# A change to a kernel

A Trainium2 kernel in raw Bass. Each change is traced through the code before it is run; then its result is given, and at the end why.

## The inputs

From the reference program:

~~~python
kernel_name = 'mk_xattn_ffn_d1_seqx_r4_89e812'
~~~

The reference program's inputs, by name, type and shape:

~~~text
x: float32 [4, 512, 512]
ctx_512: float32 [4, 512, 128]
L0_xattn_Wq: float32 [128, 128]
L0_xattn_Wk: float32 [128, 128]
L0_xattn_gamma_raw: float32 []
L0_ffn_router_w: float32 [512, 32]
L0_ffn_router_bias: float32 [32]
L0_ffn_w_gate: float32 [32, 512, 256]
L0_ffn_w_up: float32 [32, 512, 256]
L0_ffn_w_down: float32 [32, 256, 512]
L0_ffn_sw_gate: float32 [512, 512]
L0_ffn_sw_up: float32 [512, 512]
L0_ffn_sw_down: float32 [512, 512]
~~~

## The kernel

This version passes the check below. Parts that the changes do not touch are left out, as marked.

~~~python
from contextlib import ExitStack
import numpy as np
import concourse.bass as bass
from concourse import mybir
F32 = mybir.dt.float32
F16 = mybir.dt.float16
ALU = mybir.AluOpType
I32 = mybir.dt.int32
ACT = mybir.ActivationFunctionType
AX = mybir.AxisListType
P = 128
HEADS = 4
# ... lines 13 to 22 left out
class Chain:
    def __init__(self, engine, sem, base=0):
        self.engine, self.sem, self.base, self.n = engine, sem, base, 0
    def done(self, instruction):
        self.n += 1
        instruction.then_inc(self.sem, 1)
    def settle(self):
        self.engine.wait_ge(self.sem, self.base + self.n)
    def step(self, instruction):
        self.done(instruction)
        self.settle()
def xattn_moe_kernel(nc, x, ctx_in, Wq, Wk, gamma_raw, router_w, router_bias, w_gate, w_up, w_down,
                     sw_gate, sw_up, sw_down, out):
    B, N, H = x.shape
# ... lines 37 to 39 left out
    RT = N // P
    KC = H // P
    IC = I // P
    TT = B * RT
    SH = SI // I
    EG = E // GROUPS
    KEEP = max(1, int(N * TOP_K_RATIO))
    LEAST = TT * TOP_EXPERTS
    PLAIN = LEAST + E // 4 + 2
    SKIP = 8
    LAST_SKIP = PLAIN + (LEAST + E - 1 - PLAIN) // SKIP * SKIP
    NT = LAST_SKIP + SKIP + 2
    XG = 4
    YS = 4
    assert PLAIN % XG == SKIP % XG + 2
# ... lines 55 to 62 left out
    assert D == P and N == 512 and H == 512 and IC == 2
    with ExitStack() as stack:
        def sb(name, shape, dt=F32):
            return stack.enter_context(nc.sbuf_tensor(name, shape, dt))
        def sem(name):
            return stack.enter_context(nc.semaphore(name))
        bank = [stack.enter_context(nc.psum_tensor(f"bank{i}", [P, 512], F32)) for i in range(8)]
        xT16 = sb("xT16", [P, 2, KC, TT * P], F16)
        route = sb("route", [P, TT, E])
        acc = sb("acc", [P, TT, H])
        before = sb("before", [P, P])
        ones = sb("ones", [P, P])
        slot_base = sb("slot_base", [P, E], I32)
        slot_basef = sb("slot_basef", [P, E])
        row_id = sb("row_id", [P, TT], I32)
        row_idf = sb("row_idf", [P, TT])
        trash = sb("trash", [P, 1], I32)
        trashf = sb("trashf", [P, 1])
        tile_no = sb("tile_no", [P, NT], I32)
        tile_nof = sb("tile_nof", [P, NT])
        j_of = sb("j_of", [P, 1], I32)
        j_off = sb("j_off", [P, 1])
        expand = sb("expand", [E, TT * E])
        chosen = sb("chosen", [P, TT, E])
# ... lines 87 to 93 stand in the diff
            "wT_ready wT_copied ctxT_ready hT_ready qk_ready qk_copied sim_ready sim_copied gamma_ready "
# ... lines 95 to 106 stand in the diff
        def gu_slot(n, part, piece):
            if isinstance(n, int):
                return gu16[:, n % WS, part, 2 * piece:2 * piece + 2, :].rearrange("p k n -> p (k n)")
            return gu16[:, bass.ds(n % WS, 1), part, 2 * piece:2 * piece + 2, :].rearrange("p a k n -> p (a k n)")
        def dn_slot(n, part):
            if isinstance(n, int):
# ... lines 113 to 115 left out
        def stage_gu(n, piece):
            if isinstance(n, int):
# ... lines 118 to 120 left out
        def stage_dn(n):
            if isinstance(n, int):
                return (stage["first_dn"][:, :, :] if n == 0 else stage["dn"][:, n % 2]).rearrange("p k h -> p (k h)")
            return stage["dn"][:, bass.ds(n % 2, 1)].rearrange("p s k h -> p (s k h)")
        def load(sp, n, parity, g, u, d):
            done = n * (16 * PIECES) - 16 * PIECES
            if not (isinstance(n, int) and n < 3):
                sp.wait_ge(S["weights_low"], done)
            if not (isinstance(n, int) and n < 2):
                sp.wait_ge(S["weights_loaded"], done)
            gu, dn = (stage["first_gu"], stage["first_dn"]) if isinstance(n, int) and n == 0 else (stage["gu"][:, parity], stage["dn"][:, parity])
            arrived = S["first_loaded"] if isinstance(n, int) and n == 0 else S["weights_loaded"]
            sp.dma_start(gu[:, :, 0, :], g.rearrange("(k p) i -> p k i", p=P)).then_inc(arrived, 16)
            sp.dma_start(gu[:, :, 1, :], u.rearrange("(k p) i -> p k i", p=P)).then_inc(arrived, 16)
            sp.dma_start(dn[:, :, :], d.rearrange("(k p) h -> p k h", p=P)).then_inc(arrived, 16)
        def convert_high(act, n):
            if isinstance(n, int) and n == 0:
# ... lines 138 to 143 left out
        def convert_low(dve, n):
            for piece in range(2):
                dve.wait_ge(S["weights_high"], PIECES * n + (piece + 1))
                nc.vector.scalar_tensor_tensor(gu_slot(n, 1, piece), stage_gu(n, piece), W_SCALE, gu_slot(n, 0, piece),
                                               ALU.mult, ALU.subtract).then_inc(S["weights_low"], 16)
            dve.wait_ge(S["weights_high"], PIECES * n + PIECES)
            nc.vector.scalar_tensor_tensor(dn_slot(n, 1), stage_dn(n), W_SCALE, dn_slot(n, 0),
                                           ALU.mult, ALU.subtract).then_inc(S["weights_low"], 16)
        phase = stack.enter_context(ExitStack())
        def sb(name, shape, dt=F32):
            return phase.enter_context(nc.sbuf_tensor(name, shape, dt))
        stage["first_gu"] = sb("first_gu", [P, KC, 2, I])
        stage["first_dn"] = sb("first_dn", [P, IC, H])
        zeros = sb("zeros", [P, H])
        w_qk = sb("w_qk", [P, 2, D])
        w_qkT = sb("w_qkT", [P, 2, D])
        gcol = sb("gcol", [P, 4])
        rw = sb("rw", [P, KC, E])
# ... lines 162 to 168 stand in the diff
        sim = sb("sim", [P, RT, N])
        adj = sb("adj", [P, RT, N])
        under = tmp = sb("under", [P, RT, N])
        xT32 = under[:, :, :].rearrange("p i (k t) -> p i k t", k=KC)
# ... lines 173 to 178 stand in the diff
        ve = sb("ve", [P, 2, RT])
        sd = sb("sd", [P, 2, RT])
# ... lines 181 to 183 left out
        coefA = sb("coefA", [P, RT])
        coefB = sb("coefB", [P, RT])
# ... lines 186 to 196 left out
        one_to_8i = sb("one_to_8i", [P, 8], I32)
# ... lines 198 to 201 left out
        missed_i = sb("missed_i", [1, 1], I32)
# ... lines 203 to 216 left out
        wsel = sb("wsel", [P, RT, E])
        wsum = sb("wsum", [P, RT])
# ... lines 219 to 226 stand in the diff
                for i, w in enumerate((Wq, Wk)):
                    sp.dma_start(w_qk[:, i, :], w).then_inc(S["small_loaded"], 16)
# ... lines 229 to 236 stand in the diff
                for b in range(B):
                    if b >= 1:
                        sp.wait_ge(S["ctxT_ready"], b)
                    sp.dma_start(ctx_sb[:, :, :], ctx_in[b].rearrange("(i p) d -> p i d", p=P)).then_inc(S["ctx_loaded"], 16)
                    if b >= 1:
                        sp.wait_ge(S["base_ready"], b * RT)
                    sp.dma_start(x_sb[:, :, :], x[b].rearrange("(i p) h -> p i h", p=P)).then_inc(S["x_loaded"], 16)
                    if b >= 1:
                        store_rows(sp, b - 1)
                load(sp, 0, 0, sw_gate[:, 0:I], sw_up[:, 0:I], sw_down[0:I, :])
                store_rows(sp, B - 1)
                sp.wait_ge(S["rows_stored"], 16 * (B + 1))
                sp.wait_ge(S["zeroed"], 16 * 3)
            @block.gpsimd
            def _(pool):
                nc.gpsimd.memset(ident[:, :], 0.0).then_inc(S["ident_zero"], 1)
                pool.wait_ge(S["ident_zero"], 1)
# ... lines 254 to 259 stand in the diff
                ch = Chain(pool, S["const_step"])
                ch.done(nc.gpsimd.memset(ones[:, :], 1.0))
                ch.done(nc.gpsimd.memset(before[:, :], 1.0))
                ch.done(nc.gpsimd.memset(expand[:, :], 1.0))
                ch.done(nc.gpsimd.iota(slot_base[:, :], [[TT * P, E]], base=1, channel_multiplier=0))
                ch.done(nc.gpsimd.iota(row_id[:, :], [[P, TT]], base=1, channel_multiplier=1))
                ch.done(nc.gpsimd.iota(trash[:, :], [[0, 1]], base=TT * P + 1, channel_multiplier=1))
                ch.done(nc.gpsimd.iota(tile_no[:, :], [[1, NT]], base=0, channel_multiplier=0))
                ch.done(nc.gpsimd.iota(j_of[:, :], [[0, 1]], base=0, channel_multiplier=1))
                ch.settle()
                ch.done(nc.gpsimd.affine_select(out=before[:, :], in_=before[:, :], compare_op=ALU.is_ge, fill=0.0, base=-1,
                                         pattern=[[1, P]], channel_multiplier=-1))
                ch.step(nc.gpsimd.affine_select(out=expand[:, :], in_=expand[:, :], compare_op=ALU.is_ge, fill=0.0, base=0,
                                         pattern=[[1, TT * E]], channel_multiplier=-TT))
                nc.gpsimd.affine_select(out=expand[:, :], in_=expand[:, :], compare_op=ALU.is_ge, fill=0.0, base=TT - 1,
                                 pattern=[[-1, TT * E]], channel_multiplier=TT).then_inc(S["pool_consts"], 1)
# ... lines 276 to 286 stand in the diff
                pe.wait_ge(S["small_loaded"], 5 * 16)
                for i in range(2):
                    nc.tensor.transpose(bank[1][:, i * D:(i + 1) * D], w_qk[:, i, :], ident[:, :]).then_inc(S["wT_ready"], 1)
                pe.wait_ge(S["wT_copied"], 1)
                def queries_keys(b):
                    pe.wait_ge(S["ctx_loaded"], b * 16 + 16)
                    for i in range(RT):
                        t = nc.tensor.transpose(bank[0][:, i * P:(i + 1) * P], ctx_sb[:, i, :], ident[:, :])
                    t.then_inc(S["ctxT_ready"], 1)
                    pe.wait_ge(S["hT_ready"], b + 1)
                    if b >= 2:
                        pe.wait_ge(S["xT32_ready"], RT * (b - 1))
                    for i in range(2):
                        nc.tensor.matmul(bank[1 + i][:, :], w_qkT[:, i, :], hT[:, :], start=True, stop=True).then_inc(S["qk_ready"], 1)
                def similarities(b):
                    pe.wait_ge(S["qk_copied"], 2 * b + 2)
                    for i in range(RT):
                        if b >= 1:
                            pe.wait_ge(S["adjT_used"], RT * (b - 1) + i + 1)
# ... lines 306 to 312 stand in the diff
                    pe.wait_ge(S["few_ready"], b + 1)
                    nc.tensor.matmul(bank[7][0:1, P:P + RT], ones_col[:, :], few[:, :], start=True, stop=True).then_inc(S["few_summed"], 1)
                    pe.wait_ge(S["sim_copied"], RT * b + RT)
                    pe.wait_ge(S["adj_ready"], RT * b + RT)
                    for i in range(RT):
                        for j in range(RT):
                            t = nc.tensor.transpose(bank[3 + i][:, j * P:(j + 1) * P], adj[:, j, i * P:(i + 1) * P], ident[:, :])
# ... lines 320 to 322 left out
                    pe.wait_ge(S["xn_ready"], b + 1)
                    for i in range(RT):
                        if i >= 2:
                            pe.wait_ge(S["xT32_ready"], RT * b + i - 1)
                        for k in range(KC):
                            t = nc.tensor.transpose(bank[1 + i % 2][:, k * P:(k + 1) * P], xn[:, i, k * P:(k + 1) * P], ident[:, :])
                        t.then_inc(S["xnT_ready"], 1)
                    if b >= 1:
                        pe.wait_ge(S["scores_ready"], b)
                    for i in range(RT):
                        pe.wait_ge(S["xT32_ready"], RT * b + i + 1)
                        for k in range(KC):
                            t = nc.tensor.matmul(bank[7][:, i * E:(i + 1) * E], xT32[:, i, k, :], rw[:, k, :],
                                                 start=(k == 0), stop=(k == KC - 1))
                    t.then_inc(S["logits_ready"], 1)
            @block.scalar
            def _(act):
                act.wait_ge(S["small_loaded"], 5 * 16)
                nc.scalar.activation(gcol[:, 1:2], gcol[:, 0:1], ACT.Sigmoid).then_inc(S["gamma_ready"], 1)
# ... lines 342 to 344 left out
                def queries_keys(b):
                    act.wait_ge(S["ctxT_ready"], b + 1)
                    nc.scalar.copy(hT[:, :], bank[0][:, :]).then_inc(S["hT_ready"], 1)
                    for i, t in enumerate((qT, kT)):
                        act.wait_ge(S["qk_ready"], 2 * b + i + 1)
                        nc.scalar.copy(t[:, :], bank[1 + i][:, :]).then_inc(S["qk_copied"], 1)
# ... lines 351 to 364 left out
                for b in range(B):
# ... lines 366 to 373 left out
                    else:
                        convert_high(act, 0)
# ... lines 376 to 381 stand in the diff
                    act.wait_ge(S["logits_ready"], b + 1)
                    nc.scalar.activation(scores[:, :, :], bank[7][:, 0:RT * E].rearrange("p (i e) -> p i e", e=E),
                                         ACT.Sigmoid).then_inc(S["scores_ready"], 1)
# ... lines 385 to 387 left out
            def _(dve):
                dve.wait_ge(S["wT_ready"], 2)
                nc.vector.tensor_copy(w_qkT[:, :, :], bank[1][:, 0:2 * D].rearrange("p (a d) -> p a d", a=2)).then_inc(S["wT_copied"], 1)
                dve.wait_ge(S["gamma_ready"], 1)
# ... lines 392 to 398 stand in the diff
                    v.tensor_scalar(ve[:, :, :], mv[:, :, :, 1], EPS, None, ALU.add).then_inc(S["var_ready"], 1)
                def inverse_std(nth):
# ... lines 401 to 403 left out
                    ch.step(v.tensor_tensor(nt[:, :], rs[:, :], rs[:, :], ALU.mult))
                    ch.step(v.tensor_tensor(nt2[:, :], nt[:, :], ve[:, 0, :], ALU.mult))
                    ch.step(v.tensor_scalar(nt[:, :], nt2[:, :], -0.5, 1.5, ALU.mult, ALU.add))
                    ch.step(v.tensor_tensor(rs[:, :], rs[:, :], nt[:, :], ALU.mult))
                def x_stats(b, tiles):
                    dve.wait_ge(S["x_loaded"], b * 16 + 16)
                    for i in tiles:
                        ch.done(v.bn_stats(x_st6[:, i, :], x_sb[:, i, :]))
# ... lines 412 to 421 left out
                def coefficients(b):
                    inverse_std(2 * b + 1)
                    ch.step(v.tensor_scalar(nt[:, :], rs[:, :], gcol[:, 2:3], None, ALU.mult))
                    ch.done(v.tensor_scalar(coefA[:, :], nt[:, :], 1.0, None, ALU.add))
                    v.scalar_tensor_tensor(coefB[:, :], nt[:, :], -1.0, mv[:, 0, :, 0], ALU.mult, ALU.mult).then_inc(S["coef_ready"], 1)
                def first_guess(b):
                    ch.done(v.tensor_scalar(slope[:, 0:DVE_TILES], sd[:, 1, 0:DVE_TILES], 1.0 / (N * DENSITY), None, ALU.mult))
                    ch.done(v.tensor_scalar(slope[:, DVE_TILES:], sd[:, 1, DVE_TILES:], -0.5 / (N * DENSITY), None, ALU.mult))
                    v.scalar_tensor_tensor(mid[:, :], sd[:, 1, :], QUANTILE, mv[:, 1, :, 0], ALU.mult, ALU.add).then_inc(S["mid_ready"], 1)
                    dve.wait_ge(S["mid_ready"], b * (STEPS + 1) + 1)
                def batch(b):
                    own, acts = slice(0, DVE_TILES), slice(DVE_TILES, RT)
                    for k in range(STEPS):
                        for i in range(DVE_TILES):
                            ch.done(v.tensor_scalar(junk[:, i, :], sim[:, i, :], mid[:, i:i + 1], 0.0, ALU.is_ge, ALU.add,
                                                    accum_out=cnt[:, i:i + 1]))
                        ch.settle()
                        ch.done(v.scalar_tensor_tensor(dlt[:, own], cnt[:, own], -WANTED, slope[:, own], ALU.add, ALU.mult))
                        dve.wait_ge(S["act_counted"], (b * STEPS + k + 1) * (RT - DVE_TILES))
                        ch.step(v.scalar_tensor_tensor(dlt[:, acts], act_cnt[:, acts], 2 * WANTED - N, slope[:, acts], ALU.add, ALU.mult))
                        v.scalar_tensor_tensor(mid[:, :], dlt[:, :], DAMPING[k], mid[:, :], ALU.mult, ALU.add).then_inc(S["mid_ready"], 1)
# ... lines 443 to 447 left out
                    for i in range(RT):
                        ch.done(v.scalar_tensor_tensor(under[:, i, :], junk[:, i, :], LOWEST, sim[:, i, :], ALU.mult, ALU.add))
# ... lines 450 to 452 left out
                    ch.step(v.tensor_scalar(rank[:, :], cnt[:, :], -1.0, float(KEEP), ALU.mult, ALU.add))
                    ch.step(v.tensor_tensor(at_rank[:, :, :], one_to_8[:, :].unsqueeze(1).to_broadcast([P, RT, 8]),
                                            rank[:, :].unsqueeze(2).to_broadcast([P, RT, 8]), ALU.is_equal))
                    v.tensor_reduce(few[:, :], at_rank[:, :, :], AX.X, ALU.add).then_inc(S["few_ready"], 1)
                    ch.step(v.tensor_tensor(top8[:, :, :], top8[:, :, :], at_rank[:, :, :], ALU.mult))
                    ch.step(v.tensor_reduce(lo[:, :], top8[:, :, :], AX.X, ALU.add))
                    dve.wait_ge(S["few_summed"], b + 1)
                    ch.step(v.tensor_reduce(missed[:, :], bank[7][0:1, P:P + RT], AX.X, ALU.add))
                    ch.step(v.tensor_scalar(missed_i[:, :], missed[:, :], -1.0, float(N), ALU.mult, ALU.add))
                    if b + 1 < B:
                        x_stats(b + 1, range(0, RT // 2))
                    with dve.If(dve.value_load(missed_i[0:1, 0:1], min_val=0, max_val=N) > 0):
# ... lines 465 to 467 left out
                        own.step(v.tensor_tensor(rng[:, :], mx[:, :], lo[:, :], ALU.subtract))
                        own.step(v.tensor_scalar(rng[:, :], rng[:, :], 0.5, None, ALU.mult))
                        per = RT + 4
                        with dve.Fori(0, BISECTIONS) as it:
                            inner = Chain(dve, S[f"fallback{b}"], it * per + own.n)
                            inner.step(v.tensor_tensor(mid[:, :], lo[:, :], rng[:, :], ALU.add))
                            for i in range(RT):
                                inner.done(v.tensor_scalar(junk[:, i, :], sim[:, i, :], mid[:, i:i + 1], 0.0, ALU.is_ge, ALU.add,
                                                           accum_out=cnt[:, i:i + 1]))
                            inner.settle()
                            inner.step(v.scalar_tensor_tensor(dlt[:, :], cnt[:, :], KEEP - 0.5, rng[:, :], ALU.is_ge, ALU.mult))
                            inner.done(v.tensor_tensor(lo[:, :], lo[:, :], dlt[:, :], ALU.add))
                            inner.step(v.tensor_scalar(rng[:, :], rng[:, :], 0.5, None, ALU.mult))
                            assert inner.n == per
                    dve.wait_ge(S["sig_ready"], b + 1)
                    for i in range(RT):
                        v.scalar_tensor_tensor(adj[:, i, :], sim[:, i, :], lo[:, i:i + 1], adj[:, i, :],
                                               ALU.is_ge, ALU.mult).then_inc(S["adj_ready"], 1)
# ... lines 486 to 489 left out
                    for i in range(RT):
                        dve.wait_ge(S["adjT_ready"], RT * b + i + 1)
# ... lines 492 to 498 stand in the diff
                    ch.settle()
                    for i in range(RT):
                        ch.done(v.bn_aggr(mv[:, 0, i, :], st6[:, i, :]))
                    ch.settle()
# ... lines 503 to 509 stand in the diff
                        if i < RT - 1:
                            ch.done(t)
                    t.then_inc(S["xn_ready"], 1)
                    dve.wait_ge(S["xn_ready"], b + 1)
                    if b + 1 < B:
                        x_variances(b + 1)
                    def low_part(i):
                        dve.wait_ge(S["xhi_ready"], RT * b + i + 1)
                        v.tensor_tensor(xT16[:, 1, :, columns(b, i)], xT32[:, i, :, :], xT16[:, 0, :, columns(b, i)],
                                        ALU.subtract).then_inc(S["xlo_ready"], 1)
                    for i in range(RT):
                        dve.wait_ge(S["xnT_ready"], RT * b + i + 1)
                        v.tensor_copy(xT32[:, i, :, :], bank[1 + i % 2][:, :].rearrange("p (k t) -> p k t", k=KC)).then_inc(S["xT32_ready"], 1)
# ... lines 523 to 530 left out
                    dve.wait_ge(S["scores_ready"], b + 1)
                    ch.step(v.tensor_tensor(sg[:, :, :], scores[:, :, :], bias[:, :].unsqueeze(1).to_broadcast([P, RT, E]), ALU.add))
# ... lines 533 to 541 left out
                    ch.step(v.tensor_tensor(gs[:, :, 0:GROUPS], t1[:, :, :], t2[:, :, :], ALU.add))
# ... lines 543 to 550 left out
                    for i in range(RT):
                        ch.done(v.tensor_tensor(masked[:, i, :].rearrange("p (g c) -> p g c", c=EG), sg[:, i, :].rearrange("p (g c) -> p g c", c=EG),
                                                gkeep[:, i, :].unsqueeze(2).to_broadcast([P, GROUPS, EG]), ALU.mult))
# ... lines 554 to 561 left out
                    ch.step(v.scalar_tensor_tensor(wsel[:, :, :], etaken[:, :, :], LOWEST / 2, scores[:, :, :], ALU.is_le, ALU.mult))
                    ch.step(v.tensor_reduce(wsum[:, :], wsel[:, :, :], AX.X, ALU.add))
                    ch.step(v.reciprocal(wsum[:, :], wsum[:, :]))
                    for i in range(RT):
                        t = v.tensor_scalar(route[:, b * RT + i, :], wsel[:, i, :], wsum[:, i:i + 1], ROUTED_SCALE, ALU.mult, ALU.mult)
                        if i < RT - 1:
                            ch.done(t)
                    t.then_inc(S["routed"], 1)
# ... lines 570 to 575 left out
        phase.close()
        stage["gu"] = sb("stage_gu", [P, 2, KC, 2, I])
        stage["dn"] = sb("stage_dn", [P, 2, IC, H])
# ... lines 579 to 586 stand in the diff
        key8 = sb("key8", [P, TT, TOP_EXPERTS])
        key8i = sb("key8i", [P, TT, TOP_EXPERTS], I32)
        match = sb("match", [P, RT, TOP_EXPERTS, E])
# ... lines 590 to 592 left out
        n_i = sb("n_i", [E, 1], I32)
        n_t = sb("n_t", [E, 1], I32)
# ... lines 595 to 598 left out
        onehot = sb("onehot", [P, QC, NT])
        steps = sb("steps", [E, 2, NT])
        pad = sb("pad", [P, NT])
        ids = sb("ids", [P, NT])
        ids_i = sb("ids_i", [P, NT], I32)
        wts = sb("wts", [P, NT])
        tile_info = sb("tile_info", [1, 4, NT], I32)
# ... lines 606 to 613 stand in the diff
        calls = [{OPEN[h] - 1: h + 1} for h in range(SH)]
        for more in range(1, AHEAD):
            OPEN[-1] += 2
            calls[-1][OPEN[-1] - 1] = SH + more
        SN = SH * TT
        def info_of(engine, what, t):
            at = tile_info[0:1, what, t:t + 1] if isinstance(t, int) else tile_info[0:1, what, bass.ds(t, 1)]
            return engine.value_load(at, min_val=0, max_val=(E - 1, 1, 1, 16 * NT)[what])
        def three(out_ap, stationary, moving, chunks):
            parts = [(0, 0), (0, 1), (1, 0)]
            for c in range(chunks):
                for a, w in parts:
                    last = nc.tensor.matmul(out_ap, stationary(a, c), moving(w, c), start=(c == 0 and (a, w) == parts[0]),
                                            stop=(c == chunks - 1 and (a, w) == parts[-1]))
            return last
        with nc.Block() as block:
            @block.sync
            def _(sp):
                for h in range(1, SH):
                    c = slice(h * I, (h + 1) * I)
                    load(sp, h, h % 2, sw_gate[:, c], sw_up[:, c], sw_down[c, :])
                for e in range(AHEAD):
                    load(sp, SH + e, (SH + e) % 2, w_gate[e], w_up[e], w_down[e])
                with sp.Fori(0, TT) as g:
                    sp.wait_ge(S["added"], g + ((SH - 1) * TT + 1))
                    sp.dma_start(out[bass.ds(g * P, P), :], acc[:, bass.ds(g, 1), :].rearrange("p a h -> p (a h)")).then_inc(S["out_stored"], 16)
                with sp.Fori(AHEAD, E - 1, 2) as e:
                    for i in range(2):
                        load(sp, e + (i + SH), (AHEAD + SH + i) % 2,
                             *(w[i:][bass.ds(e, 1)].rearrange("a k n -> (a k) n") for w in (w_gate, w_up, w_down)))
            @block.gpsimd
            def _(pool):
# ... lines 646 to 654 left out
                g_.dma_start(tab[:, :, :, :].rearrange("p c s a -> p c (s a)"), table.rearrange("(c p s) a -> p c (s a)", p=P, s=P)).then_inc(S["table_loaded"], 16)
                pool.wait_ge(S["tables_ready"], 1)
                pool.wait_ge(S["rows_stored"], 16 * (B + 1))
# ... lines 658 to 664 stand in the diff
                    if t > YS:
                        pool.wait_ge(S[f"rows_added{(t - 1) % YS}"], info_of(pool, 3, t))
                        pool.sem_inc(S["rows_apart"], 1)
                    elif t >= 1:
                        pool.wait_ge(S[f"rows_added{(t - 1) % YS}"], 16)
                    if t >= 2:
                        pool.wait_ge(S[f"rows_added{(t - 2) % YS}"], (t - 2) // YS * 16 + 16)
                    pool.wait_ge(S["y_ready"], t + 1)
                    g_.indirect_dma_start(out, bass.IndirectOffsetOnAxis(ap=ids_i[:, t:t + 1], axis=0), y[:, t % YS, :], None,
                                          compute_op=ALU.add).then_inc(S[f"rows_added{t % YS}"], 16)
                for t in range(XG + 1):
                    gather(t)
                pool.wait_ge(S["out_stored"], 16 * TT)
                for t in range(PLAIN - 1):
                    gather(t + XG + 1)
                    scatter(t)
                for group in range(PLAIN, LEAST + E, SKIP):
                    with pool.If(info_of(pool, 2, group) > 0):
                        for t in range(group, min(group + SKIP, LEAST + E)):
                            with pool.If(info_of(pool, 2, t) > 0):
# ... lines 685 to 692 stand in the diff
                def shared(n, s, first=False):
                    act.wait_ge(S["gu_ready"], n + 1)
                    if not first:
                        act.wait_ge(S["hid_ready"], n - 1)
                    a_.activation(silu[:, s, :], bank[GU[s]][:, 0:I], ACT.Silu, scale=1.0 / W_SCALE).then_inc(S["silu_ready"], 1)
# ... lines 698 to 700 left out
                    a_.copy(hT16[:, s, 0, :], bank[HT[s]][:, 0:I]).then_inc(S["hhi_ready"], 1)
                for h in range(SH):
# ... lines 703 to 705 left out
                            convert_high(act, calls[h][n])
                    with act.Fori(OPEN[h], TT - 1, 2) as g:
# ... lines 708 to 718 stand in the diff
                        act.wait_ge(S["tile_hid"], t - 1)
                    a_.activation(silu[:, s, :], bank[GU[s]][:, 0:I], ACT.Silu, scale=1.0 / W_SCALE).then_inc(S["tile_silu"], 1)
# ... lines 721 to 723 left out
                def hidden(t, s):
                    act.wait_ge(S["tile_hidT"], t + 1)
                    if not (isinstance(t, int) and t < 2):
                        act.wait_ge(S["tile_down"], t - 1)
                    a_.copy(hT16[:, s, 0, :], bank[HT[s]][:, 0:I]).then_inc(S["tile_hhi"], 1)
                def result(t, s, slot):
                    act.wait_ge(S["tile_down"], t + 1)
                    if not (isinstance(t, int) and t < YS):
# ... lines 732 to 743 stand in the diff
                        result(t - 1, 1 - s, (i + 1) % YS)
                for t in range(YS + 2):
                    step(t, (t + 2) % YS)
                with act.Fori(YS + 2, PLAIN - 3, YS) as t:
                    for i in range(YS):
                        step(t + i, i)
                with act.Fori(PLAIN, LAST_SKIP + 1, SKIP) as t:
                    with act.If(info_of(act, 2, t) > 0):
                        for i in range(SKIP):
                            with act.If(info_of(act, 2, t + i) > 0):
                                step(t + i, i % YS)
            @block.vector
            def _(dve):
                v = nc.vector
                ch = Chain(dve, S["dispatch_step"])
                def add_shared(n, g, s):
                    dve.wait_ge(S["down_ready"], n + 1)
                    a = acc[:, g, :] if isinstance(g, int) else acc[:, bass.ds(g, 1), :].rearrange("p a h -> p (a h)")
                    v.scalar_tensor_tensor(a, bank[DN[s]][:, :], 1.0 / W_SCALE, a, ALU.mult, ALU.add).then_inc(S["added"], 1)
                def shared(n, g, s):
                    dve.wait_ge(S["silu_ready"], n + 1)
                    if not (isinstance(n, int) and n < 2):
                        dve.wait_ge(S["hidT_ready"], n - 1)
                    v.scalar_tensor_tensor(hid[:, s, :], bank[GU[s]][:, I:2 * I], 1.0 / W_SCALE, silu[:, s, :],
                                           ALU.mult, ALU.mult).then_inc(S["hid_ready"], 1)
# ... lines 769 to 771 left out
                    v.tensor_tensor(hT16[:, s, 1, :], bank[HT[s]][:, 0:I], hT16[:, s, 0, :], ALU.subtract).then_inc(S["hlo_ready"], 1)
                def find_keys():
# ... lines 774 to 777 left out
                    ch.done(v.tensor_copy(tile_nof[:, :], tile_no[:, :]))
# ... lines 779 to 795 left out
                def find_records(b):
# ... lines 797 to 803 left out
                    v.tensor_scalar(record[:, g, :, 1], record[:, g, :, 1], 1.0 / W_SCALE, None, ALU.mult).then_inc(S["records_ready"], 1)
# ... lines 805 to 811 left out
                def find_starts():
# ... lines 813 to 815 left out
                    ch.done(v.tensor_scalar(steps[:, 0, :], tile_nof[0:E, :], st[:, 0:1], None, ALU.is_ge))
                    ch.done(v.tensor_scalar(steps[:, 1, :], tile_nof[0:E, :], st[:, 0:1], None, ALU.is_equal))
                def find_slots():
# ... lines 819 to 821 left out
                    ch.step(v.tensor_scalar(target[:, :], spread[:, :, 0], j_off[:, 0:1], 1.0, ALU.add, ALU.add))
                    ch.step(v.tensor_tensor(target[:, :], target[:, :], live[:, :], ALU.mult))
                    ch.step(v.tensor_scalar(target[:, :], target[:, :], -1.0, None, ALU.add))
                    for c in range(QC):
                        t = v.tensor_scalar(onehot[:, c, :], tile_nof[:, :], target[:, c:c + 1], None, ALU.is_equal)
# ... lines 827 to 849 left out
                ch.step(v.tensor_copy(ids[:, :], bank[6][:, 0:NT]))
                ch.done(v.tensor_copy(wts[:, :], bank[6][:, NT:2 * NT]))
                ch.step(v.tensor_scalar(pad[:, :], ids[:, :], 0.0, trashf[:, 0:1], ALU.is_le, ALU.mult))
                ch.step(v.scalar_tensor_tensor(ids[:, :], ids[:, :], -1.0, pad[:, :], ALU.add, ALU.add))
                ch.done(v.tensor_copy(ids_i[:, :], ids[:, :]))
                ch.done(v.tensor_scalar(tile_info[0:1, 0, :], bank[7][0:1, 0:NT], -1.0, None, ALU.add))
# ... lines 856 to 862 stand in the diff
                ch.step(v.tensor_copy(uses_i[:, :], uses[:, :]))
                ch.step(v.tensor_scalar(uses_i[:, :], uses_i[:, :], 2, None, ALU.arith_shift_right))
                ch.step(v.tensor_copy(uses[:, :], uses_i[:, :]))
# ... lines 866 to 875 stand in the diff
                        dve.wait_ge(S["tile_hidT"], t - 1)
                    v.scalar_tensor_tensor(hid[:, s, :], bank[GU[s]][:, I:2 * I], 1.0 / W_SCALE, silu[:, s, :],
                                           ALU.mult, ALU.mult).then_inc(S["tile_hid"], 1)
                def next_weights(t):
                    with dve.If(info_of(dve, 1, t) > 0):
                        convert_low(dve, info_of(dve, 0, t) + (SH + AHEAD))
                def hidden(t, s):
# ... lines 883 to 898 stand in the diff
                    for s in range(2):
                        step(t + s, s)
# ... lines 901 to 906 left out
            def _(pe):
# ... lines 908 to 923 left out
                def gate_up(cols, s, ws):
                    return three(bank[GU[s]][:, :], lambda a, c: xT16[:, a, c, cols], lambda w, c: gu16[:, ws, w, c, :], KC)
                def transposes(s):
                    for c in range(IC):
                        t = nc.tensor.transpose(bank[HT[s]][:, c * P:(c + 1) * P], hid[:, s, c * P:(c + 1) * P], ident[:, :])
# ... lines 929 to 932 left out
                def s_down(n, s, ws):
                    pe.wait_ge(S["hlo_ready"], n + 1)
                    three(bank[DN[s]][:, :], lambda a, c: hT16[:, s, a, c * P:(c + 1) * P], lambda w, c: dn16[:, ws, w, c, :], IC).then_inc(S["down_ready"], 1)
                def s_tile(n, cols, s, h, prev):
                    if not (isinstance(n, int) and n < 2):
                        pe.wait_ge(S["hid_ready"], n - 1)
                    gate_up(cols, s, h % WS).then_inc(S["gu_ready"], 1)
                    if not (isinstance(n, int) and n < 1):
                        if not (isinstance(n, int) and n < 3):
# ... lines 942 to 960 left out
                for a in range(2):
                    for c in range(QC):
                        nc.tensor.matmul(bank[6][:, a * NT:(a + 1) * NT], tab[:, c, :, a], onehot[:, c, :], start=(c == 0), stop=(c == QC - 1))
                nc.tensor.matmul(bank[7][0:1, 0:NT], ones[0:E, 0:1], steps[:, 0, :], start=True, stop=True)
                nc.tensor.matmul(bank[7][0:1, NT:2 * NT], ones[0:E - AHEAD, 0:1], steps[0:E - AHEAD, 1, :], start=True, stop=True)
                nc.tensor.matmul(bank[7][0:1, 2 * NT:3 * NT], ones[0:E, 0:1], steps[:, 1, :], start=True, stop=True)
                t = nc.tensor.matmul(bank[7][0:1, 3 * NT:3 * NT + 1], ones[0:E, 0:1], st[:, 1:2], start=True, stop=True)
# ... lines 968 to 988 stand in the diff
                    if not (isinstance(t, int) and t < 2):
                        pe.wait_ge(S["tile_hlo"], t - 1)
                    transposes(s).then_inc(S["tile_hidT"], 1)
                def down_of(t, s):
                    w_slot = (info_of(pe, 0, t) + SH) % WS
                    pe.wait_ge(S["tile_hlo"], t + 1)
                    if not (isinstance(t, int) and t < 2):
# ... lines 996 to 1014 stand in the diff
                    for i in range(4):
                        step(t + i, i)
# ... lines 1017 to 1024 left out
def kernel(**inputs):
# ... lines 1026 to 1031 left out
    for name in _INS:
# ... lines 1033 to 1035 left out
        args.append(nc.dram_tensor(f"in_{name}_dram", a.shape, _mybir.dt.from_np(a.dtype), kind="ExternalInput").ap())
    for i, (shape, dtype) in enumerate(_OUTS):
        dt = _mybir.dt.from_np(_np.dtype(dtype))
        args.append(nc.dram_tensor(f"out_{i}_dram", shape, dt, kind="ExternalOutput").ap())
    xattn_moe_kernel(nc, *args)
    r = _run(nc, [arrays], core_ids=[0])
    return _np.asarray(r.results[0]["out_0_dram"])[:4 * 512].reshape(4, 512, 512)
~~~

## The check

Each version is built for the chip and then run in the instruction-level simulator with its race detector on. The run must end, and the outputs must be finite and agree with the reference within bounds. A version can fail by a data race, a semaphore race, a deadlock, NaN or inf, wrong values, a read of memory that it has not written, or a refusal by the build. The simulator fills memory that was never written with NaN and refuses most reads of bytes that still belong to an earlier tile.

## Change 1, to the kernel above

~~~diff
--- before.py
+++ after.py
@@ -87,7 +87,7 @@
         ident = sb("ident", [P, P])
         gu16 = sb("gu16", [P, WS, 2, KC, 2 * I], F16)
         dn16 = sb("dn16", [P, WS, 2, IC, H], F16)
-        xrows = nc.dram_tensor("xrows", [TT * P + P, H], F32).ap()
+        xrows = nc.dram_tensor("xrows", [TT * P + P, 2 * H], F16).ap()
         table = nc.dram_tensor("table", [E * TT * P, 2], F32).ap()
         names = (
             "ident_zero consts pool_consts const_step small_loaded ctx_loaded x_loaded zeroed "
@@ -95,12 +95,12 @@
             "dve_step var_ready sqrt_ready coef_ready base_ready "
             "mid_ready act_counted few_ready few_summed fallback0 fallback1 fallback2 fallback3 "
             "sig_ready adj_ready adjT_ready adjT_used "
-            "xn_ready rows_stored xnT_ready xT32_ready xhi_ready xlo_ready logits_ready scores_ready routed "
+            "xn_ready halves_high halves_low rows_stored xnT_ready xT32_ready xhi_ready xlo_ready logits_ready scores_ready routed "
             "first_loaded weights_loaded weights_high weights_low "
             "dispatch_step cum_ready records_ready scattered table_loaded counts_ready count_copied starts_ready st_ready "
             "spread_ready onehot_ready ids_psum tables_ready "
             "gu_ready silu_ready hid_ready hidT_ready hhi_ready hlo_ready down_ready added out_stored "
-            "gathered0 gathered1 gathered2 gathered3 rowsT_ready rows_high rows_low "
+            "gathered0 gathered1 gathered2 gathered3 turned0 turned1 turned2 turned3 rows_here "
             "tile_gu tile_silu tile_hid tile_hidT tile_hhi tile_hlo tile_down y_ready "
             "rows_added0 rows_added1 rows_added2 rows_added3 rows_apart").split()
         S = {n: sem(n) for n in names}
@@ -162,7 +162,6 @@
         bias = sb("bias", [P, E])
         ctx_sb = sb("ctx_sb", [P, RT, D])
         x_sb = sb("x_sb", [P, RT, H])
-        base = sb("base", [P, RT, H])
         hT = sb("hT", [P, N])
         qT = sb("qT", [P, N])
         kT = sb("kT", [P, N])
@@ -173,6 +172,7 @@
         junk = sb("junk", [P, RT, N], mybir.dt.bfloat16)
         act_junk = sb("act_junk", [P, RT - DVE_TILES, N], mybir.dt.bfloat16)
         xn = sb("xn", [P, RT, H])
+        halves = sb("halves", [P, RT, 2, H], F16)
         st6 = sb("st6", [P, RT, 6])
         x_st6 = sb("x_st6", [P, RT, 6])
         mv = sb("mv", [P, 2, RT, 2])
@@ -219,8 +219,9 @@
         def columns(b, i):
             return slice(b * N + i * P, b * N + i * P + P)
         def store_rows(sp, b):
-            sp.wait_ge(S["xn_ready"], b + 1)
-            sp.dma_start(xrows[b * N:(b + 1) * N, :].rearrange("(i p) h -> p i h", p=P), xn[:, :, :]).then_inc(S["rows_stored"], 16)
+            sp.wait_ge(S["halves_low"], b + 1)
+            sp.dma_start(xrows[b * N:(b + 1) * N, :].rearrange("(i p) h -> p i h", p=P),
+                         halves[:, :, :, :].rearrange("p i a h -> p i (a h)")).then_inc(S["rows_stored"], 16)
         with nc.Block() as block:
             @block.sync
             def _(sp):
@@ -229,8 +230,8 @@
                 sp.dma_start(gcol[:, 0:1], gamma_raw.partition_broadcast(P)).then_inc(S["small_loaded"], 16)
                 sp.dma_start(rw[:, :, :], router_w.rearrange("(k p) e -> p k e", p=P)).then_inc(S["small_loaded"], 16)
                 sp.dma_start(bias[:, :], router_bias.partition_broadcast(P)).then_inc(S["small_loaded"], 16)
-                sp.wait_ge(S["consts"], 3)
-                sp.dma_start(xrows[TT * P:, :], zeros[:, :]).then_inc(S["rows_stored"], 16)
+                sp.wait_ge(S["consts"], 4)
+                sp.dma_start(xrows[TT * P:, :], halves[:, 0, :, :].rearrange("p a h -> p (a h)")).then_inc(S["rows_stored"], 16)
                 sp.dma_start(out[TT * P:, :], zeros[:, :]).then_inc(S["zeroed"], 16)
                 for c in range(2):
                     sp.dma_start(table.rearrange("(c p s) a -> c p (s a)", c=2, p=P)[c], zeros[:, 0:E * TT]).then_inc(S["zeroed"], 16)
@@ -254,6 +255,7 @@
                 nc.gpsimd.affine_select(out=ident[:, :], in_=ident[:, :], compare_op=ALU.not_equal, fill=1.0,
                                         base=0, pattern=[[-1, P]], channel_multiplier=1).then_inc(S["consts"], 1)
                 nc.gpsimd.memset(zeros[:, :], 0.0).then_inc(S["consts"], 1)
+                nc.gpsimd.memset(halves[:, 0, :, :], 0.0).then_inc(S["consts"], 1)
                 nc.gpsimd.memset(gs[:, :, GROUPS:], LOWEST).then_inc(S["consts"], 1)
                 nc.gpsimd.memset(ones_col[:, :], 1.0).then_inc(S["consts"], 1)
                 nc.gpsimd.iota(one_to_8i[:, :], [[1, 8]], base=1, channel_multiplier=0).then_inc(S["consts"], 1)
@@ -276,11 +278,11 @@
                 for b in range(B):
                     pool.wait_ge(S["coef_ready"], b + 1)
                     pool.wait_ge(S["x_loaded"], b * 16 + 16)
-                    if b >= 1:
-                        pool.wait_ge(S["xn_ready"], b)
-                    for i in range(RT):
-                        nc.gpsimd.tensor_scalar(base[:, i, :], x_sb[:, i, :], coefA[:, i:i + 1], coefB[:, i:i + 1],
+                    for i in range(RT):
+                        nc.gpsimd.tensor_scalar(acc[:, b * RT + i, :], x_sb[:, i, :], coefA[:, i:i + 1], coefB[:, i:i + 1],
                                                 ALU.mult, ALU.add).then_inc(S["base_ready"], 1)
+                    pool.wait_ge(S["halves_high"], b + 1)
+                    nc.gpsimd.tensor_tensor(halves[:, :, 1, :], xn[:, :, :], halves[:, :, 0, :], ALU.subtract).then_inc(S["halves_low"], 1)
             @block.tensor
             def _(pe):
                 pe.wait_ge(S["consts"], 1)
@@ -306,7 +308,7 @@
                         nc.tensor.matmul(bank[3 + i][:, :], qT[:, i * P:(i + 1) * P], kT[:, :], start=True, stop=True).then_inc(S["sim_ready"], 1)
                 queries_keys(0)
                 similarities(0)
-                pe.wait_ge(S["consts"], 5)
+                pe.wait_ge(S["consts"], 6)
                 for b in range(B):
                     if b + 1 < B:
                         queries_keys(b + 1)
@@ -376,6 +378,9 @@
                     root(2 * b + 2)
                     if b + 1 < B:
                         root(2 * b + 3)
+                    act.wait_ge(S["xn_ready"], b + 1)
+                    act.wait_ge(S["rows_stored"], 16 * b + 16)
+                    nc.scalar.copy(halves[:, :, 0, :], xn[:, :, :]).then_inc(S["halves_high"], 1)
                     for i in range(RT):
                         act.wait_ge(S["xT32_ready"], RT * b + i + 1)
                         nc.scalar.copy(xT16[:, 0, :, columns(b, i)], xT32[:, i, :, :]).then_inc(S["xhi_ready"], 1)
@@ -392,7 +397,7 @@
                 ch = Chain(dve, S["dve_step"])
                 ch.done(nc.vector.tensor_scalar(gcol[:, 2:3], gcol[:, 1:2], -1.0, 1.0, ALU.mult, ALU.add))
                 ch.step(nc.vector.tensor_scalar(gcol[:, 3:4], gcol[:, 1:2], 0.5, None, ALU.mult))
-                dve.wait_ge(S["consts"], 5)
+                dve.wait_ge(S["consts"], 6)
                 ch.step(nc.vector.tensor_copy(one_to_8[:, :], one_to_8i[:, :]))
                 v = nc.vector
                 def variances():
@@ -492,7 +497,7 @@
                         v.tensor_tensor(tmp[:, i, :], adj[:, i, :], bank[3 + i][:, :], ALU.add).then_inc(S["adjT_used"], 1)
                     dve.wait_ge(S["adjT_used"], RT * b + RT)
                     for i in range(RT):
-                        ch.done(v.scalar_tensor_tensor(acc[:, b * RT + i, :], tmp[:, i, :], gcol[:, 3:4], base[:, i, :], ALU.mult, ALU.add))
+                        ch.done(v.scalar_tensor_tensor(acc[:, b * RT + i, :], tmp[:, i, :], gcol[:, 3:4], acc[:, b * RT + i, :], ALU.mult, ALU.add))
                     ch.settle()
                     for i in range(RT):
                         ch.done(v.bn_stats(st6[:, i, :], acc[:, b * RT + i, :]))
@@ -503,7 +508,7 @@
                     variances()
                     inverse_std(2 * b + 2)
                     if b >= 1:
-                        dve.wait_ge(S["rows_stored"], 16 * b + 16)
+                        dve.wait_ge(S["halves_low"], b)
                     for i in range(RT):
                         t = v.tensor_scalar(xn[:, i, :], acc[:, b * RT + i, :], mv[:, 0, i, 0:1], rs[:, i:i + 1],
                                             ALU.subtract, ALU.mult)
@@ -579,8 +584,8 @@
         silu = sb("silu", [P, 2, I])
         hid = sb("hid", [P, 2, I])
         hT16 = sb("hT16", [P, 2, 2, I], F16)
-        xg = sb("xg", [P, XG, H])
-        xgT = sb("xgT", [P, 2, 2, KC, P], F16)
+        xg = sb("xg", [P, XG, 2 * H], F16)
+        xgT = sb("xgT", [P, XG, 2, KC, P], F16)
         y = sb("y", [P, YS, H])
         carry = sb("carry", [P, 2, TT, E])
         key = sb("key", [P, TT, E])
@@ -606,8 +611,8 @@
         in_use = sb("in_use", [1, 1])
         uses = sb("uses", [1, NT])
         uses_i = sb("uses_i", [1, NT], I32)
-        last_uses = sb("last_uses", [1, YS])
-        results = sb("results", [1, YS], I32)
+        last_uses = sb("last_uses", [1, 2 * YS])
+        results = sb("results", [1, 2 * YS], I32)
         GU, HT, DN = (0, 1), (2, 3), (4, 5)
         XB = (6, 7)
         OPEN = [6] + [2] * (SH - 1)
@@ -658,7 +663,7 @@
                 pool.wait_ge(S["zeroed"], 16 * 3)
                 def gather(t):
                     if t >= XG:
-                        pool.wait_ge(S["rowsT_ready"], t - XG + 1)
+                        pool.wait_ge(S[f"turned{t % XG}"], t // XG * 16)
                     g_.indirect_dma_start(xg[:, t % XG, :], None, xrows,
                                           bass.IndirectOffsetOnAxis(ap=ids_i[:, t:t + 1], axis=0)).then_inc(S[f"gathered{t % XG}"], 16)
                 def scatter(t):
@@ -685,8 +690,11 @@
                                 gather(t + XG)
                                 scatter(t - 1)
                 landed = [pool.value_load(results[0:1, s:s + 1], min_val=16, max_val=16 * NT) for s in range(YS)]
+                turned = [pool.value_load(results[0:1, YS + x:YS + x + 1], min_val=16, max_val=16 * NT) for x in range(XG)]
                 for s in range(YS):
                     pool.wait_ge(S[f"rows_added{s}"], landed[s])
+                for x in range(XG):
+                    pool.wait_ge(S[f"turned{x}"], turned[x])
             @block.scalar
             def _(act):
                 a_ = nc.scalar
@@ -708,11 +716,12 @@
                         for s in range(2):
                             shared(g + (s + h * TT), s)
                 act.wait_ge(S["tables_ready"], 1)
-                def split_rows(t, s):
-                    act.wait_ge(S["rowsT_ready"], t + 1)
-                    if not (isinstance(t, int) and t < 2):
-                        act.wait_ge(S["tile_gu"], t - 1)
-                    a_.copy(xgT[:, s, 0, :, :], bank[XB[s]][:, :].rearrange("p (k t) -> p k t", k=KC)).then_inc(S["rows_high"], 1)
+                def turn_rows(t, x):
+                    act.wait_ge(S[f"gathered{x}"], (t - x) * (16 // XG) + 16)
+                    if not (isinstance(t, int) and t < XG):
+                        act.wait_ge(S["tile_gu"], t - XG + 1)
+                    act.sem_inc(S["rows_here"], 1)
+                    a_.dma_start_transpose(xgT[:, x, :, :, :].rearrange("p a k t -> p (a k) t"), xg[:, x, :]).then_inc(S[f"turned{x}"], 16)
                 def gates(t, s):
                     act.wait_ge(S["tile_gu"], t + 1)
                     if not (isinstance(t, int) and t < 2):
@@ -732,12 +741,12 @@
                         act.wait_ge(S[f"rows_added{slot}"], (t - slot) * (16 // YS))
                     w = wts[:, t:t + 1] if isinstance(t, int) else wts[:, bass.ds(t, 1)]
                     a_.activation(y[:, slot, :], bank[DN[s]][:, :], ACT.Identity, scale=w).then_inc(S["y_ready"], 1)
-                split_rows(0, 0)
-                split_rows(1, 1)
+                for t in range(XG - 1):
+                    turn_rows(t, t)
                 def step(t, i):
                     s = i % 2
                     gates(t, s)
-                    split_rows(t + 2, s)
+                    turn_rows(t + XG - 1, (i + 1) % XG)
                     next_weights(t)
                     hidden(t, s)
                     if not (isinstance(t, int) and t < 1):
@@ -856,7 +865,8 @@
                 ch.step(v.tensor_copy(in_use[:, :], bank[7][0:1, 3 * NT:3 * NT + 1]))
                 ch.done(v.tensor_scalar(tile_info[0:1, 2, :], tile_nof[0:1, :], in_use[0:1, 0:1], None, ALU.is_le))
                 ch.step(v.tensor_scalar(in_use[:, :], in_use[:, :], PLAIN - 1.0, None, ALU.max))
-                ch.step(v.tensor_scalar(last_uses[:, :], tile_nof[0:1, YS - 1::-1], in_use[0:1, 0:1], None, ALU.add))
+                ch.done(v.tensor_scalar(last_uses[:, 0:YS], tile_nof[0:1, YS - 1::-1], in_use[0:1, 0:1], None, ALU.add))
+                ch.step(v.tensor_scalar(last_uses[:, YS:], tile_nof[0:1, 2 * YS - 2:YS - 2:-1], in_use[0:1, 0:1], None, ALU.add))
                 ch.step(v.tensor_copy(results[:, :], last_uses[:, :]))
                 ch.step(v.tensor_scalar(results[:, :], results[:, :], 2, 4, ALU.arith_shift_right, ALU.logical_shift_left))
                 ch.step(v.tensor_scalar(uses[:, :], tile_nof[0:1, :], YS - 1.0, None, ALU.add))
@@ -866,10 +876,6 @@
                 ch.step(v.scalar_tensor_tensor(uses[:, :], uses[:, :], -1.0, bank[7][0:1, 2 * NT:3 * NT], ALU.add, ALU.add))
                 ch.done(v.tensor_scalar(tile_info[0:1, 3, :], uses[:, :], 16.0, None, ALU.mult))
                 v.tensor_copy(tile_info[0:1, 1, :], bank[7][0:1, NT:2 * NT]).then_inc(S["tables_ready"], 1)
-                def split_rows(t, s):
-                    dve.wait_ge(S["rows_high"], t + 1)
-                    v.tensor_tensor(xgT[:, s, 1, :, :], bank[XB[s]][:, :].rearrange("p (k t) -> p k t", k=KC), xgT[:, s, 0, :, :],
-                                    ALU.subtract).then_inc(S["rows_low"], 1)
                 def gates(t, s):
                     dve.wait_ge(S["tile_silu"], t + 1)
                     if not (isinstance(t, int) and t < 2):
@@ -883,16 +889,12 @@
                     dve.wait_ge(S["tile_hhi"], t + 1)
                     v.tensor_tensor(hT16[:, s, 1, :], bank[HT[s]][:, 0:I], hT16[:, s, 0, :], ALU.subtract).then_inc(S["tile_hlo"], 1)
                 dve.wait_ge(S["tables_ready"], 1)
-                split_rows(0, 0)
-                split_rows(1, 1)
                 for t in range(2):
                     gates(t, t)
-                    split_rows(t + 2, t)
                     next_weights(t)
                     hidden(t, t)
                 def step(t, s):
                     gates(t, s)
-                    split_rows(t + 2, s)
                     next_weights(t)
                     hidden(t, s)
                 with dve.Fori(2, PLAIN - 1, 2) as t:
@@ -968,21 +970,14 @@
                 t.then_inc(S["ids_psum"], 1)
                 pe.wait_ge(S["tables_ready"], 1)
                 pe.wait_ge(S["hhi_ready"], SN)
-                def rows_T(t, s, x):
-                    pe.wait_ge(S[f"gathered{x}"], (t - x) * (16 // XG) + 16)
-                    if not (isinstance(t, int) and t < 2):
-                        pe.wait_ge(S["rows_low"], t - 1)
-                    for c in range(KC):
-                        last = nc.tensor.transpose(bank[XB[s]][:, c * P:(c + 1) * P], xg[:, x, c * P:(c + 1) * P], ident[:, :])
-                    last.then_inc(S["rowsT_ready"], 1)
-                def gate_up_of(t, s):
+                def gate_up_of(t, s, x):
                     e = info_of(pe, 0, t)
                     pe.wait_ge(S["weights_low"], e * (16 * PIECES) + (SH + 1) * (16 * PIECES))
-                    pe.wait_ge(S["rows_low"], t + 1)
+                    pe.wait_ge(S[f"turned{x}"], (t - x) * (16 // XG) + 16)
                     if not (isinstance(t, int) and t < 2):
                         pe.wait_ge(S["tile_hid"], t - 1)
                     w_slot = (e + SH) % WS
-                    three(bank[GU[s]][:, :], lambda a, c: xgT[:, s, a, c, :],
+                    three(bank[GU[s]][:, :], lambda a, c: xgT[:, x, a, c, :],
                           lambda w, c: gu16[:, bass.ds(w_slot, 1), w, c, :].rearrange("p a n -> p (a n)"), KC).then_inc(S["tile_gu"], 1)
                 def hidden_T(t, s):
                     pe.wait_ge(S["tile_hid"], t + 1)
@@ -996,19 +991,15 @@
                         pe.wait_ge(S["y_ready"], t - 1)
                     three(bank[DN[s]][:, :], lambda a, c: hT16[:, s, a, c * P:(c + 1) * P],
                           lambda w, c: dn16[:, bass.ds(w_slot, 1), w, c, :].rearrange("p a n -> p (a n)"), IC).then_inc(S["tile_down"], 1)
-                rows_T(0, 0, 0)
-                rows_T(1, 1, 1)
-                gate_up_of(0, 0)
+                gate_up_of(0, 0, 0)
                 for t in range(2):
-                    rows_T(t + 2, t, t + 2)
-                    gate_up_of(t + 1, 1 - t)
+                    gate_up_of(t + 1, 1 - t, t + 1)
                     hidden_T(t, t)
                     if t:
                         down_of(t - 1, 1 - t)
                 def step(t, i):
                     s = i % 2
-                    rows_T(t + 2, s, i)
-                    gate_up_of(t + 1, 1 - s)
+                    gate_up_of(t + 1, 1 - s, (i + 3) % XG)
                     hidden_T(t, s)
                     down_of(t - 1, 1 - s)
                 with pe.Fori(2, PLAIN - 3, 4) as t:
~~~

### Trace

1. Hunks in order.
- `xrows` becomes F16 `[TT*P+P, 2H]`.
- Semaphores: `halves_high`, `halves_low`, `turned0..3` and `rows_here` are new; `rowsT_ready`, `rows_high` and `rows_low` go.
- `base` (8192 B a partition) goes; `halves` (4·2·512·2 = 8192 B) comes.
- `store_rows` stores `halves` after `halves_low`; the tail rows come from a zeroed `halves[:, 0]`.
- `consts` gains one increment; its waits move 3→4 and 5→6.
- Pool writes its affine result into `acc`, then the low halves.
- ACT copies the high halves.
- DVE adds into `acc` in place; the `xn` rewrite waits on `halves_low`.
- `xg` is F16 at the same bytes; `xgT` goes from 2 to 4 slots (+4096 B); `last_uses`/`results` double.
- `gather` waits on `turned`, with final waits on it at the end of Pool.
- ACT `turn_rows` issues a DMA transpose; DVE `split_rows` and PE `rows_T` go; `gate_up_of` gets slot `x`.

2. Constants. In order the increments are ident, zeros, halves, gs, ones_col, iota: six. SP's 4 covers zeros and halves, and the 6s cover everything. Both counts agree.

3. Tail store against the first high copy: can ACT overwrite `halves[:, 0, 0]` while it is still being stored? ACT waits `rows_stored >= 16*b + 16`. For b=0 that is 16, the full count of the tail store, the only one issued so far. `store_rows(0)` waits `halves_low` 1, which follows `halves_high` 1, which follows that wait, so the two DMAs never share the count in flight. For b=1 the wait is 32, reached only when store 0 has landed. Pool writes the low half after `halves_high`, so it inherits the same order.

4. Rewriting `xn`. The old wait protected a DMA read of `xn`; now the readers are ACT (copy), Pool (subtract) and PE (transposes). `dve.wait_ge(S["halves_low"], b)` covers Pool, and ACT through `halves_high`. PE's reads of batch b-1 end before DVE's own `xnT_ready` waits in that batch. All readers are covered.

5. Is there a cycle in the first phase? SP's trip b=1 loads ctx 1, waits `base_ready` 4, loads x 1, then waits `halves_low` 1. That needs `halves_high` 1 from ACT, after `root(2)` and `root(3)`. `root(3)` needs `x_variances(1)`, hence x 1, which SP issued before `store_rows(0)`. Pool does `base` for b=0 before it waits for `halves_high` 1, so SP's `base_ready` 4 is met. In trip b=1 ACT waits `rows_stored` 32, from `store_rows(0)` in SP's same trip. For b=3, SP issues `store_rows(2)` in trip 3, giving ACT its 64, and `store_rows(3)` after the loop. No ring of waits forms.

6. `acc` in place. Pool writes `acc[:, b*RT + i, :]`, a separate slice for each batch, so the removed `xn_ready` wait guarded only the reused `base`. DVE reads the slice in the `scalar_tensor_tensor` at its old place. The wait on `base_ready` is not printed there and may lie in lines 486 to 489 left out; the diff does not touch them, and the producer's increment is unchanged. Input and output are the same elements at the same pattern, so no shifted overlap exists. Operands are fp32 in SBUF, legal for Pool.

7. Low half: `xn` fp32 minus an F16 high gives an F16 low, the same split as the old `split_rows`, only before the gather. Transposing moves values without change, so precision is that of the old form. Row layout is high 512, low 512; `rearrange("p a k t -> p (a k) t")` takes blocks 0..3 as high and 4..7 as low. It matches `xgT[:, x, a, c, :]`.

8. Legality of the transpose. The Trainium skill page on DMA allows it from SP or ACT, 2-byte dtype, into SBUF, with partitions a multiple of 16: ACT, F16, 128 partitions, SBUF. The same page warns of two transposing streams in flight; only ACT issues transposes, and Pool's gathers do not transpose. No remote writes occur either.

9. Slot numbers. ACT starts with tiles 0,1,2 in slots 0,1,2. `step(0, 2)` turns tile 3 into (2+1)%4 = 3; `step(5, 3)` turns 8 into 0. In the loop at t=6, i=0, tile 9 goes to 1. `PLAIN % 4 = 2` keeps this phase in the last loop. PE: `gate_up_of(0,0,0)`, then tiles 1 and 2 with x=1 and 2; `step(2,0)` uses tile 3 with x=3; `step(3,1)` uses tile 4 with x=0. These agree.

10. Counts and reuse. Turn 4 waits `gathered0` ≥ 4·4+16 = 32 and `tile_gu` ≥ 1, so PE has finished tile 0. Gather 4 waits `turned0` ≥ 16, so the transpose has read `xg` slot 0. PE at tile 4 waits `turned0` ≥ 32. Could a later transpose fill that count early? Turn 8 waits `tile_gu` ≥ 5, which PE signals after tile 4, so two increments on one `turned` semaphore never overlap. Likewise gather 8 follows turn 4, so `gathered0` never carries two in flight.

11. Progress. ACT `step(t)` turns tile t+3; its gather needs `turned` for t-1, already done, and sits after `scatter(t-3)` on Pool, which needs `result(t-3)` from ACT's step t-2. In the last part, Pool's trip t-1 gathers t+3 before its own scatter. Gather 4, ahead of `out_stored`, needs only turn 0, which is unconditional. Nothing waits forward.

12. Final waits. With T the last step, ACT turns up to T+3, so slot x gets (T+7-x)//4 transposes. The slice `6:2:-1` gives 6,5,4,3, hence (T+6-x)//4: one fewer for the slot of T+3. Is that a fault? The value is at most the real total, so no hang; Pool already waited this count in `gather(T+3)`, so no partial count is accepted. Only transpose T+3 is left unawaited. PE's last read is tile T+1, and no printed line touches the slot of T+3 afterwards. Gather T+4 is also unconsumed in both versions. The transpose's source was gathered and its slot's last reader, tile T-1, was awaited through `tile_gu`. It leaves a loose end, with no consumer seen.

13. Removed waits. PE's GU bank writes keep `tile_hid`; for tiles 0 and 1, `hhi_ready >= SN` follows the shared tiles' `hid`. Banks 6 and 7 lose their only later user, so their last readers (before `tables_ready`) are undisturbed. `last_uses` is written by one `done` and one `step`, settled before the copy to `results`.

14. Space: phase one is level, the second phase grows by about 4 KiB; its total cannot be formed from the printed lines.

15. Weighing. No race, hang or wrong index was found. The riskiest new access is the transpose into the reused `xgT` slot, closed by `act.wait_ge(S["tile_gu"], t - XG + 1)` together with PE's wait on `turned`. Remaining doubts are the unawaited last transpose and the builder's view of the 3-D transpose destination. The version is expected to pass.

Verdict before the run: it passes the check (chance of passing: 77 in 100).

### Result

The version failed with a semaphore race.

~~~text
SemaphoreRace: The program ends on core 0 but no engine of the core is ordered after these semaphore increments. Wait for each on core 0 before the program ends (a plain Pool drain also waits for Pool's own DMAs):
  semaphore $175 turned0: Activation (I-7872) (incremented it to 608)
~~~

## Trying a fix

Step 12 found this. The message's 608 on `turned0` is 38 increments of 16, so the last transpose is tile 148, T is 145, and `turned[0]` holds (145+6)//4*16 = 592. The `last_uses` slice must start one higher; `landed` ends at T-1 and is right.

~~~diff
--- before.py
+++ after.py
@@ -867,5 +867,5 @@
                 ch.step(v.tensor_scalar(in_use[:, :], in_use[:, :], PLAIN - 1.0, None, ALU.max))
                 ch.done(v.tensor_scalar(last_uses[:, 0:YS], tile_nof[0:1, YS - 1::-1], in_use[0:1, 0:1], None, ALU.add))
-                ch.step(v.tensor_scalar(last_uses[:, YS:], tile_nof[0:1, 2 * YS - 2:YS - 2:-1], in_use[0:1, 0:1], None, ALU.add))
+                ch.step(v.tensor_scalar(last_uses[:, YS:], tile_nof[0:1, 2 * YS - 1:YS - 1:-1], in_use[0:1, 0:1], None, ALU.add))
                 ch.step(v.tensor_copy(results[:, :], last_uses[:, :]))
                 ch.step(v.tensor_scalar(results[:, :], results[:, :], 2, 4, ALU.arith_shift_right, ALU.logical_shift_left))
~~~

The slice now gives 7, 6, 5, 4, so slot x is awaited to (T+7-x)//4 transposes, exactly what ACT issues through tile T+3; slot 0 reaches 608. The gather of T+3 precedes Pool's final waits and its transpose needs only `tile_gu` of T, so no deadlock should follow. The shape and space stay equal. The remaining risk is another fault hidden behind the first, such as wrong values from the transpose. Chance of passing: 90 in 100.

The patched version passed the check.

The pass confirms that the awaited total was one transpose short and that no second fault lay behind it in the check; the patched version was not run on a chip. The patch cures the fault, since Pool now really waits for the last transpose. It keeps every part of the change and gives up only an end of program that left that transpose unawaited. A closing wait on ACT for the same totals would serve too.

## Why change 1 failed

The rule comes from the message: some engine must be ordered after every DMA's semaphore increment before the program ends. Here that falls to Pool's closing loop over `turned`, because the last transposes have no later gather or matmul that waits for them.

Before the change the rows were turned by PE, and ACT's `split_rows(t + 2, s)` waited on `rowsT_ready` for each tile that `rows_T(t + 2, s, i)` had turned. The last increment therefore had a waiter without any closing loop.

No printed line consumes the last transpose. No run here shows whether one still in flight at program end harms a chip run.

The trace in hindsight. Step 12 reached the fault and then dismissed it: "one fewer for the slot of T+3", "Only transpose T+3 is left unawaited". It assumed that an increment matters only if some later instruction uses the data. Pool's closing loops over `rows_added` and `turned` show another purpose: they wait for the last increments before the end, and one loop is new in this very change. A closing wait that stops one short defeats itself.

Step 12 also leaned on "Gather T+4 is also unconsumed in both versions". The comparison does not hold: the gather is Pool's own DMA, which the message says a plain Pool drain covers (likely what protects it), while the transpose is issued by `a_.dma_start_transpose` on Activation.

Step 12 had both formulas and needed only to require that they be equal. Step 15 then listed the unawaited transpose as a mere doubt and forecast a pass. Its other doubt, the 3-D transpose destination, did not come true: the patched version was built and passed with it.

To carry over. When a change adds DMAs, compute each final semaphore total from the last loop trip, prefetch distance included, and see that some engine is ordered after the last increment before the program ends, even when nothing reads the last transfer. A closing wait that is the only one to cover it must reach the full total.
